# A change to a kernel

A Trainium2 kernel in Tile for eight cores. Each change is traced through the code before it is run; then its result is given, and at the end why.

## The inputs

From the reference program:

~~~python
kernel_name = 'mk_decoder_postln_d1_seqx_r4_2f5ab5'
~~~

The reference program's inputs, by name, type and shape, before any split over the cores:

~~~text
x: bfloat16 [8, 256, 256]
ctx_1024: bfloat16 [8, 256, 256]
L0_attn_Wq: bfloat16 [256, 256]
L0_attn_Wk: bfloat16 [256, 256]
L0_attn_Wv: bfloat16 [256, 256]
L0_attn_Wf: bfloat16 [256, 256]
L0_attn_g_norm_w: bfloat16 [64]
L0_attn_Wo: bfloat16 [256, 256]
L0_xattn_W_Q: bfloat16 [16, 256, 16]
L0_xattn_W_K: bfloat16 [16, 256, 16]
L0_xattn_W_V: bfloat16 [16, 256, 16]
L0_xattn_g_w: bfloat16 [256, 256]
L0_xattn_g_b: bfloat16 [256]
L0_xattn_out_w: bfloat16 [256, 256]
L0_xattn_out_b: bfloat16 [256]
L0_ffn_w1: bfloat16 [256, 1024]
L0_ffn_b1: bfloat16 [1024]
L0_ffn_w2: bfloat16 [1024, 256]
L0_ffn_b2: bfloat16 [256]
~~~

## The kernel

This version passes the check below.

~~~python
import numpy as np
import ml_dtypes
from concourse import mybir
BF = mybir.dt.bfloat16
F32 = mybir.dt.float32
AF = mybir.ActivationFunctionType
OP = mybir.AluOpType
AX = mybir.AxisListType
ID, DM, TRI = 0, 128, 512
NA = 640
CCAT, M64, BO64, BO16, BDM, ONE, EK = 0, 384, 448, 576, 704, 832, 960
NB = 1472
def input_shard_spec():
    b = (("core_a", "core_b", "hbm"), None, None)
    return {"x": b, "ctx_1024": b}
def _consts():
    a = np.zeros((128, NA), np.float32)
    c = np.zeros((128, NB), np.float32)
    i = np.arange(128)
    eye = np.eye(128, dtype=np.float32)
    ci, co = eye - 1.0 / 256, np.full((128, 128), -1.0 / 256, np.float32)
    a[:, ID:ID + 128] = eye
    le = (i[:, None] <= i[None, :]).astype(np.float32)
    half = (i[:, None] <= 63).astype(np.float32)
    d = [half - le, 1.0 - le, np.broadcast_to(half, (128, 128))]
    a[:, DM:DM + 384] = np.concatenate(d, 1) / 8.0
    a[:, TRI:TRI + 128] = le
    c[:, CCAT:CCAT + 384] = np.concatenate([ci, co, ci], 1)
    c[:, M64:M64 + 64] = ((i[:, None] % 64) <= np.arange(64)[None, :])
    c[:, BO64:BO64 + 128] = (i[:, None] // 64 == i[None, :] // 64) / 64.0
    c[:, BO16:BO16 + 128] = (i[:, None] // 16 == i[None, :] // 16) / 16.0
    c[:, BDM:BDM + 128] = (i[:, None] // 16 == i[None, :] // 16)
    c[:, ONE:ONE + 128] = 1.0 / 256
    dd = np.arange(256)
    c[:, EK:EK + 256] = (dd[None, :] == 2 * i[:, None])
    c[:, EK + 256:EK + 512] = (dd[None, :] == 2 * i[:, None] + 1)
    return a.astype(ml_dtypes.bfloat16), c.astype(ml_dtypes.bfloat16)
def _rope():
    p = np.arange(128)
    t = np.arange(256, dtype=np.float64)
    gam = 1.0 - np.exp(np.linspace(np.log(1.0 / 32.0), np.log(1.0 / 512.0), 16))
    base = (np.arange(0, 16, 2) + 0.4 * 16) / (1.4 * 16)
    inv = 1.0 / 10000.0 ** (np.arange(8) / 8.0)
    out = np.zeros((128, 4, 2, 256))
    for g in range(2):
        h = g * 8 + p // 16
        e = p % 16
        f = e // 2
        sgn = np.where(e % 2 == 0, -1.0, 1.0)
        ang = t[None, :] * inv[f][:, None]
        sc = base[f][:, None] ** ((t[None, :] - 128) / 512.0)
        dec = gam[h][:, None] ** (t[None, :] - 128)
        out[:, 0, g] = np.cos(ang) * sc * dec
        out[:, 1, g] = np.sin(ang) * sc * dec * sgn[:, None]
        out[:, 2, g] = np.cos(ang) / sc / dec
        out[:, 3, g] = np.sin(ang) / sc / dec * sgn[:, None]
    return out.reshape(128, 2048).astype(np.float32).astype(ml_dtypes.bfloat16)
def kernel(tc, ins, outs):
    nc = tc.nc
    out = outs[0]
    V, S, P, T = nc.vector, nc.scalar, nc.gpsimd, nc.tensor
    ca, cb = _consts()
    adram = nc.inline_tensor(ca, name="kconsta")
    bdram = nc.inline_tensor(cb, name="kconstb")
    rdram = nc.inline_tensor(_rope(), name="krope")
    with tc.sbuf_pool(name="sb", bufs=1) as sb, tc.psum_pool(name="ps", bufs=1) as ps:
        def tl(shape, dt, name):
            return sb.tile(shape, dt, name=name, tag=name)
        tags = {0: ("A", 3), 1: ("B", 3), 2: ("C", 1), 3: ("W", 1)}
        def pt(q, shape, dt=F32):
            tag, n = tags[q]
            return ps.tile(shape, dt, name="bk" + tag, tag=tag, bufs=n)
        def mm(o, l, r, st=True, sp=True, **kw):
            last[0] = T.matmul(o, l, r, start=st, stop=sp, **kw)
            return last[0]
        last = [None]
        def warm(n, cols=256):
            a = last[0]
            for _ in range(n):
                i = T.matmul(wp[:, 0:cols], wz[:, 0:128], wz[:, 0:cols], start=True, stop=True)
                after(i, a)
        def act(o, i, f, **kw):
            return S.activation(o, i, f, **kw)
        def tt(o, a, b, op, e=None):
            return (e or V).tensor_tensor(o, a, b, op)
        def after(late, *early):
            for e in early:
                tc.add_manual_dep(
                    late.ins, e.ins.name,
                    mybir.DependencyInfo(mybir.DependencyClass.NoSync, mybir.DependencyReason.DATA),
                    reason="activation table order")
        l_silu = S.preload_act_table(AF.Silu)
        def wload(eng, key, name, n=256):
            w = tl([128, 2, n], BF, name)
            eng.dma_start(out=w[:], in_=ins[key].rearrange("(p k) n -> p k n", k=2))
            return w
        Y = nc.sync
        wz = tl([128, 512], BF, "wz")
        V.memset(wz[:], 0.0)
        x_sb = tl([128, 2, 256], BF, "x_sb")
        Y.dma_start(out=x_sb[:], in_=ins["x"].rearrange("o (a p) d -> p (o a) d", p=128))
        cA = tl([128, NA], BF, "cA")
        S.dma_start(out=cA[:], in_=adram[:, :])
        Wq = wload(Y, "L0_attn_Wq", "Wq")
        Wk = wload(S, "L0_attn_Wk", "Wk")
        Wf = wload(Y, "L0_attn_Wf", "Wf")
        ctx_sb = tl([128, 2, 256], BF, "ctx_sb")
        S.dma_start(out=ctx_sb[:], in_=ins["ctx_1024"].rearrange("o (a p) d -> p (o a) d", p=128))
        def hload(eng, key, name):
            w = tl([128, 16, 2, 16], BF, name)
            eng.dma_start(out=w[:].rearrange("p h k e -> p h (k e)"), in_=ins[key].rearrange("h (p k) e -> p h (k e)", k=2))
            return w
        Xk0 = hload(Y, "L0_xattn_W_K", "Xk0")
        rope = tl([128, 4, 2, 256], BF, "rope")
        rview = rdram.rearrange("p (a g t) -> p a g t", a=4, g=2)
        Y.dma_start(out=rope[:, 2:4], in_=rview[:, 2:4])
        Xv = hload(Y, "L0_xattn_W_V", "Xv")
        Wv = wload(Y, "L0_attn_Wv", "Wv")
        cB = tl([128, NB], BF, "cB")
        Y.dma_start(out=cB[:], in_=bdram[:, :])
        Wo = tl([128, 2, 256], BF, "Wo")
        Y.dma_start(out=Wo[:], in_=ins["L0_attn_Wo"].rearrange("(a p) n -> p a n", p=128))
        Xq0 = hload(Y, "L0_xattn_W_Q", "Xq0")
        Y.dma_start(out=rope[:, 0:2], in_=rview[:, 0:2])
        gw = tl([128, 2, 256], BF, "gw")
        Y.dma_start(out=gw[:], in_=ins["L0_xattn_g_w"].rearrange("(a p) n -> p a n", p=128))
        ow = wload(Y, "L0_xattn_out_w", "ow")
        w1 = wload(Y, "L0_ffn_w1", "w1", 1024)
        w2 = tl([128, 8, 256], BF, "w2")
        Y.dma_start(out=w2[:], in_=ins["L0_ffn_w2"].rearrange("(a p) n -> p a n", p=128))
        ones = tl([128, 128], BF, "ones")
        P.memset(ones[:], 1.0)
        ident = cA[:, ID:ID + 128]
        tri = cA[:, TRI:TRI + 128]
        m64 = cB[:, M64:M64 + 64]
        bo64 = cB[:, BO64:BO64 + 128]
        bo16 = cB[:, BO16:BO16 + 128]
        bdm = cB[:, BDM:BDM + 128]
        one = cB[:, ONE:ONE + 128]
        def cmat(k, k2):
            return cB[:, CCAT:CCAT + 128] if k == k2 else cB[:, CCAT + 128:CCAT + 256]
        def transposed(src, o, s, q, eng=None):
            p = pt(q, [128, 2, 128], BF)
            for k in range(2):
                T.transpose(p[:, k], src[:, s, k::2], ident)
            return V.tensor_copy(o[:, :, s * 128:(s + 1) * 128], p[:])
        def ordered(w, name):
            r = tl([128, 2, 16, 16], BF, name)
            P.tensor_copy(r[:], w[:].rearrange("p h k e -> p k h e"))
            return r
        def swapped(w, name):
            r = tl([128, 2, 16, 16], BF, name)
            a = w[:].rearrange("p h k (i two) -> p k h i two", two=2)
            b = r[:].rearrange("p k h (i two) -> p k h i two", two=2)
            for k in range(2):
                P.tensor_copy(b[:, k, :, :, 0], a[:, k, :, :, 1])
                P.tensor_copy(b[:, k, :, :, 1], a[:, k, :, :, 0])
            return r
        Xk = ordered(Xk0, "Xk")
        Xks = swapped(Xk0, "Xks")
        xvt = tl([128, 16, 2, 8], F32, "xvt")
        tt(xvt[:], Xv[:, :, :, 0:8], Xv[:, :, :, 8:16], OP.add, P)
        for n in (4, 2, 1):
            tt(xvt[:, :, :, 0:n], xvt[:, :, :, 0:n], xvt[:, :, :, n:2 * n], OP.add, P)
        P.tensor_scalar(xvt[:, :, :, 0:1], xvt[:, :, :, 0:1], 1.0 / 16, None, OP.mult)
        Xvc = tl([128, 2, 16, 16], BF, "Xvc")
        for k in range(2):
            tt(Xvc[:, k], Xv[:, :, k], xvt[:, :, k, 0:1].broadcast_to([128, 16, 16]), OP.subtract, P)
        gn = tl([128, 1], BF, "gn")
        for q in range(2):
            P.dma_start(out=gn[q * 64:(q + 1) * 64, :], in_=ins["L0_attn_g_norm_w"].rearrange("(p o) -> p o", o=1))
        rows = tl([128, 1792], BF, "rows")
        P.memset(rows[:], 0.0)
        for key, lo, hi in (("L0_xattn_g_b", 0, 256), ("L0_ffn_b2", 512, 768),
                            ("L0_ffn_b1", 768, 1792)):
            P.dma_start(out=rows[0:1, lo:hi], in_=ins[key].rearrange("(o n) -> o n", o=1))
        obc = tl([128, 2], BF, "obc")
        P.dma_start(out=obc[:], in_=ins["L0_xattn_out_b"].rearrange("(p k) -> p k", k=2))
        Xq = ordered(Xq0, "Xq")
        Xqs = swapped(Xq0, "Xqs")
        gnf = tl([128, 1], F32, "gnf")
        P.tensor_copy(gnf[:], gn[:])
        def tree_mean(src, t, n):
            h = n // 2
            tt(t[..., 0:h], src[..., 0:h], src[..., h:n], OP.add, P)
            while h > 1:
                h //= 2
                tt(t[..., 0:h], t[..., 0:h], t[..., h:2 * h], OP.add, P)
            P.tensor_scalar(t[..., 0:1], t[..., 0:1], 1.0 / n, None, OP.mult)
        wm = tl([128, 2, 128], F32, "wm")
        tree_mean(Wo, wm, 256)
        vps = []
        for s in range(2):
            vp = tl([128, 2, 8, 2, 16], BF, f"vp{s}")
            P.memset(vp[:], 0.0)
            vps.append(vp)
        C = range(2)
        TS = [slice(c * 128, (c + 1) * 128) for c in C]
        xT = tl([128, 2, 256], BF, "xT")
        wp = pt(3, [128, 512])
        for _ in range(6):
            mm(wp[:], wz[:, 0:128], wz[:])
        for c in C:
            xT_dve = transposed(x_sb, xT, c, c)
        qk, v_, f8, s_, aa = [None] * 2, [None] * 2, [None] * 2, [None] * 2, [None] * 2
        silu_i = []
        for c in C:
            zq = pt(c, [128, 4, 128])
            for j, W in enumerate((Wq, Wk)):
                for hp in range(2):
                    for k in range(2):
                        mm(zq[:, 2 * j + hp], W[:, k, hp * 128:(hp + 1) * 128], xT[:, k, TS[c]], k == 0, k == 1)
            qk[c] = tl([128, 4, 128], BF, f"qk{c}")
            i = act(qk[c][:].rearrange("p a t -> p (a t)"), zq[:].rearrange("p a t -> p (a t)"), AF.Silu)
            after(i, l_silu)
            silu_i.append(i)
        l_le = S.preload_act_table_set("natural_log_exp_and_others")
        after(l_le, *silu_i)
        zf = [None] * 2
        for c in C:
            z = zf[c] = pt(c, [128, 256])
            for k in range(2):
                a_pe = mm(z[:], xT[:, k, TS[c]], Wf[:, k, :], k == 0, k == 1)
            warm(3)
            aa[c] = tl([128, 256], F32, f"fa{c}")
            act(aa[c][:], z[:], AF.Abs)
        for c in C:
            a, z = aa[c], zf[c]
            after(act(a[:], a[:], AF.Exp, scale=-1.0), l_le)
            act(a[:], a[:], AF.Ln, bias=1.0)
            f8[c] = tl([128, 256], BF, f"f8{c}")
            V.scalar_tensor_tensor(f8[c][:], z[:], 0.0, a[:], OP.min, OP.subtract)
            ge = tl([128, 256], F32, f"ge{c}")
            act(ge[:], f8[c][:], AF.Exp, scale=0.125)
            s_[c] = tl([128, 256], F32, f"s{c}")
            a_dve = V.tensor_scalar(s_[c][:], ge[:], -1.0, 1.0, OP.mult, OP.add)
        with tc.issue_after(a_pe.ins), tc.issue_after(xT_dve.ins):
            cT = tl([128, 2, 256], BF, "cT")
            for s in C:
                transposed(ctx_sb, cT, s, 2)
            kh = tl([128, 2, 256], BF, "kh")
            kht = tl([128, 2, 256], BF, "kht")
            for j, ww in enumerate((Xk, Xks)):
                p = pt(2, [128, 2, 256])
                wv = ww[:].rearrange("p k h e -> p k (h e)")
                for g in range(2):
                    for k in range(2):
                        mm(p[:, g], wv[:, k, g * 128:(g + 1) * 128], cT[:, k], k == 0, k == 1)
                k_dve = tt((kh if j == 0 else kht)[:], p[:], rope[:, 2 + j], OP.mult)
            tt(kh[:], kh[:], kht[:], OP.add)
        def dmat(i):
            return cA[:, DM + 128 * i:DM + 128 * (i + 1)]
        E_, St, StT = [None] * 2, [None] * 2, [None] * 2
        def decay(c):
            A = pt(c, [128, c + 1, 256])
            if c == 0:
                mm(A[:, 0], dmat(0), f8[0][:])
            else:
                mm(A[:, 0], dmat(1), f8[0][:], True, False)
                mm(A[:, 0], dmat(2), f8[1][:], False, True)
                mm(A[:, 1], dmat(0), f8[1][:])
            warm(3)
            X = tl([128, c + 1, 256], F32, f"X{c}")
            act(X[:], A[:], AF.Exp)
            E = E_[c] = tl([128, 256], F32, f"E{c}")
            act(E[:], A[:, c], AF.Exp, scale=-1.0)
            W = St[c] = tl([128, c + 1, 256], BF, f"St{c}")
            for j in range(c + 1):
                tt(W[:, j], X[:, j], s_[j][:], OP.mult)
        for c in C:
            decay(c)
        def values(c):
            pv = pt(c, [128, 256])
            for k in range(2):
                mm(pv[:], xT[:, k, TS[c]], Wv[:, k, :], k == 0, k == 1)
            v_[c] = tl([128, 256], BF, f"v{c}")
            act(v_[c][:], pv[:], AF.Copy)
        def st_transposed(c):
            p = pt(c, [128, 2 * (c + 1), 128], BF)
            for j in range(c + 1):
                for hp in range(2):
                    T.transpose(p[:, 2 * j + hp], St[c][:, j, hp * 128:(hp + 1) * 128], ident)
            WT = StT[c] = tl([128, 2 * (c + 1), 128], BF, f"StT{c}")
            act(WT[:], p[:], AF.Copy)
        s2_dve, s2_pe = [None], [None]
        def causal_scores(c, lhs, rhs, scale, name):
            res = []
            for par in range(2):
                pr = slice(par * 64, par * 64 + 64)
                p = pt(c, [128, 2, c + 1, 128])
                for hp in range(2):
                    for j in range(c + 1):
                        s2_pe[0] = mm(p[:, hp, j], lhs(j, hp)[pr], rhs(hp)[pr])
                if par == 1:
                    warm(3)
                r = tl([128, 2, c + 1, 128], BF, f"{name}{c}{par}")
                s2_dve[0] = V.scalar_tensor_tensor(
                    r[:, :, c], p[:, :, c], scale, tri.unsqueeze(1).broadcast_to([128, 2, 128]),
                    OP.mult, OP.mult)
                if c == 1:
                    act(r[:, :, 0], p[:, :, 0], AF.Copy, scale=scale)
                res.append(r)
            return res
        D = (1, 0)
        sc = {c: causal_scores(c, lambda j, hp: qk[j][:, 2 + hp], lambda hp: qk[c][:, hp], 0.125, "sc") for c in D}
        sc_pe = s2_pe[0]
        for c in D:
            st_transposed(c)
            values(c)
        L_, Z_, PT = [None] * 2, [None] * 2, [None] * 2
        for c in D:
            U = pt(c, [128, 256])
            for h in range(4):
                hp, par = h // 2, h % 2
                for j in range(c + 1):
                    mm(U[:, h * 64:(h + 1) * 64], sc[c][par][:, hp, j], St[c][:, j, h * 64:(h + 1) * 64], j == 0, j == c)
            warm(3)
            L = L_[c] = tl([128, 256], F32, f"L{c}")
            tt(L[:], U[:], E_[c][:], OP.mult)
            mx = tl([128, 4], F32, f"mx{c}")
            L4 = L[:].rearrange("p (h m) -> p h m", h=4)
            V.tensor_reduce(mx[:], L4, AX.X, OP.max)
            tt(L4, L4, mx[:].unsqueeze(2).broadcast_to([128, 4, 64]), OP.subtract)
            act(L[:], L[:], AF.Exp)
        for c in D:
            L4 = L_[c][:].rearrange("p (h m) -> p h m", h=4)
            Pt = tl([128, 256], BF, f"Pt{c}")
            tt(Pt[:], L_[c][:], E_[c][:], OP.mult)
            p = pt(c, [128, 2, 128], BF)
            for hp in range(2):
                T.transpose(p[:, hp], Pt[:, hp * 128:(hp + 1) * 128], ident)
            warm(3)
            PT[c] = tl([128, 2, 128], BF, f"PT{c}")
            act(PT[c][:], p[:], AF.Copy)
            Z = tl([128, 4], F32, f"Z{c}")
            V.tensor_reduce(Z[:], L4, AX.X, OP.add)
            V.scalar_tensor_tensor(Z[:], Z[:], 1e-5, Z[:], OP.mult, OP.mult)
            zhl = tl([128, 2, 4], BF, f"zhl{c}")
            P.tensor_copy(zhl[:, 0], Z[:])
            tt(zhl[:, 1], Z[:], zhl[:, 0], OP.subtract, P)
            Z_[c] = tl([128, 2, 4, 64], BF, f"Z2{c}")
            P.tensor_copy(Z_[c][:], zhl[:].unsqueeze(3).broadcast_to([128, 2, 4, 64]))
        s2 = {c: causal_scores(c, lambda j, hp: StT[c][:, 2 * j + hp], lambda hp: PT[c][:, hp], 1.0, "s2") for c in D}
        a2_dve = s2_dve[0]
        with tc.issue_after(sc_pe.ins):
            gwT = tl([128, 2, 256], BF, "gwT")
            p = pt(2, [128, 2, 2, 128], BF)
            for k in range(2):
                for g in range(2):
                    T.transpose(p[:, k, g], gw[:, g, k::2], ident)
            act(gwT[:], p[:].rearrange("p k g d -> p k (g d)"), AF.Copy)
            owT = tl([128, 2, 256], BF, "owT")
            p = pt(2, [128, 2, 256])
            for g in range(2):
                for k in range(2):
                    mm(p[:, g], ow[:, k, g * 128:(g + 1) * 128], cB[:, CCAT + 128 * k:CCAT + 128 * k + 256], k == 0, k == 1)
            act(owT[:], p[:], AF.Copy)
            p = pt(2, [128, 256])
            for k in range(2):
                mm(p[0:1], obc[:, k:k + 1], cB[:, CCAT + 128 * k:CCAT + 128 * k + 256], k == 0, k == 1)
            act(rows[0:1, 256:512], p[0:1], AF.Copy)
        with tc.issue_after(a_pe.ins), tc.issue_after(a_dve.ins):
            par = tl([128, 2], F32, "par")
            V.tensor_reduce(
                par[:], cB[:, BDM:BDM + 128].rearrange("p (r two e) -> p two r e", two=2, e=16)[:, :, :, 0], AX.X, OP.add)
            kpar = []
            for j in range(2):
                kp = tl([128, 2, 256], BF, f"kp{j}")
                V.tensor_scalar(kp[:], kh[:], par[:, j:j + 1], None, OP.mult)
                kpar.append(kp)
            xv = []
            kN = tl([128, 2, 256], BF, "kN")
            for s in C:
                ts = TS[s]
                p = pt(2, [128, 256])
                for k in range(2):
                    mm(p[:], cT[:, k, ts], Xvc[:, k].rearrange("p h e -> p (h e)"), k == 0, k == 1)
                vp = vps[s]
                vv = tl([128, 256], BF, f"xv{s}")
                act(vv[:], p[:], AF.Copy)
                pr = vv[:].rearrange("p (r two e) -> p r two e", two=2, e=16)
                for j in range(2):
                    P.tensor_copy(vp[:, j, :, j], pr[:, :, j])
                xv.append((vv, vp))
                pk = pt(2, [128, 2, 128], BF)
                for g in range(2):
                    T.transpose(pk[:, g], kh[:, g, ts], ident)
                act(kN[:, s], pk[:].rearrange("p g e -> p (g e)"), AF.Copy)
            stt = []
            for c in range(1, 4):
                p = pt(2, [128, 2, 128])
                for g in range(2):
                    gs = slice(g * 128, (g + 1) * 128)
                    n = (c + 1) // 2
                    for s in range(n):
                        r = slice(0, 64) if (s + 1) * 2 > c else slice(0, 128)
                        mm(p[:, g], kN[r, s, gs], xv[s][0][r, gs], s == 0, s == n - 1)
                st = tl([128, 2, 128], BF, f"st{c}")
                tt(st[:], p[:], bdm.unsqueeze(1).broadcast_to([128, 2, 128]), OP.mult)
                stt.append(st)
        with tc.issue_after(a2_dve.ins):
            Woc = tl([128, 2, 256], BF, "Woc")
            for hp in range(2):
                V.tensor_scalar(Woc[:, hp], Wo[:, hp], wm[:, hp, 0:1], gnf[:], OP.subtract, OP.mult)
        on_ = [None] * 2
        for c in D:
            o = pt(c, [128, 2, 128])
            for hp in range(2):
                for par in range(2):
                    h = 2 * hp + par
                    for j in range(c + 1):
                        mm(o[par * 64:par * 64 + 64, hp], v_[j][:, h * 64:(h + 1) * 64], s2[c][par][:, hp, j], j == 0, j == c)
            warm(3)
            sq = tl([128, 256], BF, f"osq{c}")
            of = o[:].rearrange("p a t -> p (a t)")
            act(sq[:], of, AF.Square)
            ss = pt(c, [128, 256])
            for hp in range(2):
                hs = slice(hp * 128, hp * 128 + 128)
                for n in range(2):
                    mm(ss[:, hs], Z_[c][:, n, 2 * hp:2 * hp + 2].rearrange("p a v -> p (a v)"), ident, n == 0, False)
                mm(ss[:, hs], bo64, sq[:, hs], False, True)
            warm(3)
            r = tl([128, 256], F32, f"or{c}")
            act(r[:], ss[:], AF.Ln)
            act(r[:], r[:], AF.Exp, scale=-0.5)
            on = on_[c] = tl([128, 2, 128], BF, f"on{c}")
            tt(on[:].rearrange("p a t -> p (a t)"), of, r[:], OP.mult)
        def norm_T(c, y, name):
            warm(3)
            sq = tl([128, 2, 128], BF, name + "sq")
            act(sq[:], y[:], AF.Square)
            var = pt(c, [128, 128])
            for k in range(2):
                mm(var[:], one, sq[:, k], k == 0, k == 1)
            warm(3)
            r = tl([128, 128], F32, name + "r")
            act(r[:], var[:], AF.Ln, bias=1e-5)
            i = act(r[:], r[:], AF.Exp, scale=-0.5)
            o = tl([128, 2, 128], BF, name + "o")
            tt(o[:], y[:], r[:].unsqueeze(1).broadcast_to([128, 2, 128]), OP.mult)
            return o, i
        x1 = [None] * 2
        for c in D:
            y = pt(c, [128, 2, 128])
            for k in range(2):
                for k2 in range(2):
                    mm(y[:, k], cmat(k, k2), xT[:, k2, TS[c]], k2 == 0, False)
                for hp in range(2):
                    mm(y[:, k], Woc[:, hp, k::2], on_[c][:, hp], False, hp == 1)
            x1[c], _ = norm_T(c, y, f"n1{c}")
        qh, gate = [None] * 2, [None] * 2
        for c in D:
            qh[c] = tl([128, 2, 128], BF, f"qh{c}")
            tmp = tl([128, 2, 128], BF, f"qt{c}")
            for j, ww in enumerate((Xq, Xqs)):
                p = pt(c, [128, 2, 128])
                wv = ww[:].rearrange("p k h e -> p k (h e)")
                for g in range(2):
                    for k in range(2):
                        mm(p[:, g], wv[:, k, g * 128:(g + 1) * 128], x1[c][:, k], k == 0, k == 1)
                tt((qh[c] if j == 0 else tmp)[:], p[:], rope[:, j, :, TS[c]], OP.mult)
            tt(qh[c][:], qh[c][:], tmp[:], OP.add)
        for c in D:
            pg = pt(c, [128, 2, 128])
            for g in range(2):
                mm(pg[:, g], rows[:, g * 128:(g + 1) * 128], ones[:], True, False)
                for k in range(2):
                    mm(pg[:, g], gwT[:, k, g * 128:(g + 1) * 128], x1[c][:, k], False, k == 1)
            pgf = pg[:].rearrange("p g t -> p (g t)")
            warm(3)
            zc = tl([128, 256], F32, f"xg{c}")
            act(zc[:], pgf, AF.Relu, bias=40.0)
            act(zc[:], zc[:], AF.Exp, scale=-1.0, bias=40.0)
            act(zc[:], zc[:], AF.Ln, bias=1.0)
            act(zc[:], zc[:], AF.Exp, scale=-1.0)
            gate[c] = tl([128, 2, 128], BF, f"gate{c}")
            tt(gate[c][:].rearrange("p g t -> p (g t)"), pgf, zc[:], OP.mult)
        sims = [[], []]
        for c in D:
            for r in range(4):
                rs = slice(32 * r, 32 * r + 32)
                p = pt(c, [128, 4, 64])
                for g in range(2):
                    for j in range(2):
                        for ch in range(2):
                            cs = slice(c * 128 + ch * 64, c * 128 + ch * 64 + 64)
                            mm(p[ch * 64:ch * 64 + 64, 2 * g + j], kpar[j][rs, g, cs],
                               qh[c][rs, g, ch * 64:ch * 64 + 64], tile_position=(32 * r, 64 * ch))
                m = tl([128, 4, 64], BF, f"sim{c}{r}")
                tt(m[:], p[:], m64.unsqueeze(1).broadcast_to([128, 4, 64]), OP.mult)
                sims[c].append(m)
        x2, ln2 = [None] * 2, []
        for c in D:
            rt = tl([128, 2, 128], BF, f"rt{c}")
            rsq = tl([128, 2, 128], BF, f"rsq{c}")
            for ch in range(2):
                n = 2 * c + ch
                hs = slice(ch * 64, ch * 64 + 64)
                p = pt(c, [128, 2, 64])
                for g in range(2):
                    if n > 0:
                        mm(p[:, g], stt[n - 1][:, g], qh[c][:, g, hs], True, False)
                    for r in range(4):
                        for j in range(2):
                            mm(p[32 * r:32 * r + 32, g],
                               xv[c][1][hs, j, 4 * g + r].rearrange("p a e -> p (a e)"),
                               sims[c][r][hs, 2 * g + j],
                               n == 0 and j == 0, j == 1, tile_position=(64 * ch, 32 * r))
                act(rsq[:, :, hs], p[:], AF.Square)
                tt(rt[:, :, hs], p[:], gate[c][:, :, hs], OP.mult)
            ss = pt(c, [128, 256])
            mm(ss[:], bo16, rsq[:].rearrange("p g t -> p (g t)"))
            warm(3)
            rr = tl([128, 256], F32, f"rrl{c}")
            act(rr[:], ss[:], AF.Ln, bias=1e-5)
            rb = tl([128, 256], BF, f"rr{c}")
            act(rb[:], rr[:], AF.Exp, scale=-0.5)
            rg = tl([128, 2, 128], BF, f"rg{c}")
            tt(rg[:].rearrange("p g t -> p (g t)"), rt[:].rearrange("p g t -> p (g t)"), rb[:], OP.mult)
            y = pt(c, [128, 2, 128])
            for k in range(2):
                mm(y[:, k], rows[:, 256 + 128 * k:384 + 128 * k], ones[:], True, False)
                for k2 in range(2):
                    mm(y[:, k], cmat(k, k2), x1[c][:, k2], False, False)
                for g in range(2):
                    mm(y[:, k], owT[:, g, k * 128:(k + 1) * 128], rg[:, g], False, g == 1)
            x2[c], i = norm_T(c, y, f"n2{c}")
            ln2.append(i)
        l_ge = S.preload_act_table(AF.Gelu)
        after(l_ge, *ln2)
        ys, hTs, gel = [None] * 2, [None] * 2, []
        for c in D:
            hT = hTs[c] = tl([128, 8, 128], BF, f"hT{c}")
            for half in range(2):
                p = pt(c, [128, 4, 128])
                for f in range(4):
                    ff = half * 4 + f
                    mm(p[:, f], rows[:, 768 + ff * 128:768 + (ff + 1) * 128], ones[:], True, False)
                    for k in range(2):
                        mm(p[:, f], w1[:, k, ff * 128:(ff + 1) * 128], x2[c][:, k], False, k == 1)
                warm(3)
                i = act(hT[:, half * 4:half * 4 + 4], p[:], AF.Gelu)
                after(i, l_ge)
                gel.append(i)
        for c in D:
            hT = hTs[c]
            y = ys[c] = pt(c, [128, 256])
            mm(y[:], ones[:], rows[:, 512:768], True, False)
            for k in range(2):
                mm(y[:], x2[c][:, k], cB[:, EK + 256 * k:EK + 256 * k + 256], False, False)
            for f in range(8):
                mm(y[:], hT[:, f], w2[:, f], False, f == 7)
        l_le2 = S.preload_act_table_set("natural_log_exp_and_others")
        after(l_le2, *gel)
        mine = tl([128, 2, 256], BF, "mine")
        every = tl([128, 8, 2, 256], BF, "every")
        for c in D:
            y = ys[c]
            bs = tl([128, 6], F32, f"bs{c}")
            V.bn_stats(bs[:], y[:])
            mv = tl([128, 2], F32, f"mv{c}")
            V.bn_aggr(mv[:], bs[:])
            rs = tl([128, 1], F32, f"rs{c}")
            after(act(rs[:], mv[:, 1:2], AF.Ln, bias=1e-5), l_le2)
            act(rs[:], rs[:], AF.Exp, scale=-0.5)
            V.tensor_scalar(mine[:, c], y[:], mv[:, 0:1], rs[:], OP.subtract, OP.mult)
        with tc.collective(replica_groups=[list(range(8))], shared_outs=[every[:]], sems=1) as cc:
            (recv,) = cc.sems
            inc = cc.remote_dma_broadcast_einops(
                every[:].rearrange("p r a d -> p r (a d)"), mine[:].rearrange("p a d -> p (a d)"),
                remote_sem=recv, repeat="R p f -> S p R f")
            cc.wait_inc(recv, inc, acquire=[every[:]])
        for h in range(2):
            (nc.sync if h == 0 else S).dma_start(
                out=out[h * 4:h * 4 + 4].rearrange("r (a p) d -> p r a d", p=128), in_=every[:, h * 4:h * 4 + 4])
~~~

## The check

Each version is built for the chip and then run in the instruction-level simulator with its race detector on. The run must end, and the outputs must be finite and agree with the reference within bounds. A version can fail by a data race, a semaphore race, a deadlock, NaN or inf, wrong values, a read of memory that it has not written, or a refusal by the build. The simulator fills memory that was never written with NaN and refuses most reads of bytes that still belong to an earlier tile. Tile gives a tile its slot at its first write; tiles of one tag take their slots in the order in which the code first writes them, while other ready work may be reordered; a deadlock over slots is found when the kernel is built.

## Change 1, to the kernel above

~~~diff
--- before.py
+++ after.py
@@ -66,7 +66,7 @@
     with tc.sbuf_pool(name="sb", bufs=1) as sb, tc.psum_pool(name="ps", bufs=1) as ps:
         def tl(shape, dt, name):
             return sb.tile(shape, dt, name=name, tag=name)
-        tags = {0: ("A", 3), 1: ("B", 3), 2: ("C", 1), 3: ("W", 1)}
+        tags = {0: ("A", 3), 1: ("B", 3), 2: ("C", 3), 3: ("W", 1)}
         def pt(q, shape, dt=F32):
             tag, n = tags[q]
             return ps.tile(shape, dt, name="bk" + tag, tag=tag, bufs=n)
@@ -197,9 +197,9 @@
         C = range(2)
         TS = [slice(c * 128, (c + 1) * 128) for c in C]
         xT = tl([128, 2, 256], BF, "xT")
-        wp = pt(3, [128, 512])
-        for _ in range(6):
-            mm(wp[:], wz[:, 0:128], wz[:])
+        wp = pt(3, [128, 256])
+        for _ in range(11):
+            mm(wp[:], wz[:, 0:128], wz[:, 0:256])
         for c in C:
             xT_dve = transposed(x_sb, xT, c, c)
         qk, v_, f8, s_, aa = [None] * 2, [None] * 2, [None] * 2, [None] * 2, [None] * 2
@@ -241,12 +241,12 @@
             kh = tl([128, 2, 256], BF, "kh")
             kht = tl([128, 2, 256], BF, "kht")
             for j, ww in enumerate((Xk, Xks)):
-                p = pt(2, [128, 2, 256])
                 wv = ww[:].rearrange("p k h e -> p k (h e)")
                 for g in range(2):
+                    p = pt(2, [128, 256])
                     for k in range(2):
-                        mm(p[:, g], wv[:, k, g * 128:(g + 1) * 128], cT[:, k], k == 0, k == 1)
-                k_dve = tt((kh if j == 0 else kht)[:], p[:], rope[:, 2 + j], OP.mult)
+                        a_k = mm(p[:], wv[:, k, g * 128:(g + 1) * 128], cT[:, k], k == 0, k == 1)
+                    tt((kh if j == 0 else kht)[:, g], p[:], rope[:, 2 + j, g], OP.mult)
             tt(kh[:], kh[:], kht[:], OP.add)
         def dmat(i):
             return cA[:, DM + 128 * i:DM + 128 * (i + 1)]
@@ -350,11 +350,11 @@
                     T.transpose(p[:, k, g], gw[:, g, k::2], ident)
             act(gwT[:], p[:].rearrange("p k g d -> p k (g d)"), AF.Copy)
             owT = tl([128, 2, 256], BF, "owT")
-            p = pt(2, [128, 2, 256])
             for g in range(2):
+                p = pt(2, [128, 256])
                 for k in range(2):
-                    mm(p[:, g], ow[:, k, g * 128:(g + 1) * 128], cB[:, CCAT + 128 * k:CCAT + 128 * k + 256], k == 0, k == 1)
-            act(owT[:], p[:], AF.Copy)
+                    mm(p[:], ow[:, k, g * 128:(g + 1) * 128], cB[:, CCAT + 128 * k:CCAT + 128 * k + 256], k == 0, k == 1)
+                act(owT[:, g], p[:], AF.Copy)
             p = pt(2, [128, 256])
             for k in range(2):
                 mm(p[0:1], obc[:, k:k + 1], cB[:, CCAT + 128 * k:CCAT + 128 * k + 256], k == 0, k == 1)
~~~

### Trace

1. The hunks in order.
   - `tags`: tag "C" goes from `bufs=1` to `bufs=3` in the PSUM pool.
   - `wp`: shape `[128, 512]` F32 becomes `[128, 256]` F32 under tag "W"; six 512-column matmuls become eleven 256-column ones.
   - `kh`/`kht`: one `[128, 2, 256]` tile of tag "C" per `j` becomes one `[128, 256]` tile per `(j, g)`; the product is written per `g`; `a_k` is a new name and `k_dve` goes.
   - `owT`: one `[128, 2, 256]` tile becomes two `[128, 256]` tiles, each evacuated by its own Copy.

2. PSUM space. Tags share slots sized to the largest tile of the tag, and PSUM is padded to one bank (2 KiB). Is any tile above a bank? Tag A/B: `zq` is 4*128*4 = 2048 bytes; `A` for c=1 is 2*256*4 = 2048; `causal_scores` for c=1 is 2*2*128*4 = 2048; `y` for the FFN is 1024. So each slot is one bank. A has 3 and B has 3, which makes 6 banks.
   Tag C: the largest tile in the new version is sought. `transposed` is `[128,2,128]` BF, 512 bytes; `[128,256]` F32, 1024; `gwT` is `[128,2,2,128]` BF, 1024; `pk` is 512; the `stt` tile is `[128,2,128]` F32, 1024. So the largest is 1024 bytes.
   Tag W: `wp` is now 256*4 = 1024 bytes.

3. Do the slots fit? If every slot is padded to a bank, the count is 3 + 3 + 3 + 1 = 10 banks of 2 KiB, that is 20480 bytes per partition. The Trainium skill gives 8 banks, 16 KiB per partition. Before the change the count was 3 + 3 + 1 + 1 = 8 banks, exactly full. The change adds two slots to C and removes none.

4. Could the smaller tiles share a bank? The edits shrink precisely the two oversized C tiles and `wp` to 1024 bytes, as if half-bank slots were intended: C at 3*1024 = 3072 and W at 1024 sum to 4096 bytes, which with 6*2048 = 12288 gives 16384 bytes, exactly 16 KiB. So under unpadded slots the sum fits to the byte, and under padded slots it is 20480 and does not. Which rule holds is the deciding point. The statement for the pool is explicit: "SBUF padded to 32×128B; PSUM padded to one bank". A second statement is that two live tiles never share a bank. Both point to padding, and nothing printed turns it off: neither `ps.tile(shape, dt, name="bk" + tag, tag=tag, bufs=n)` nor `tc.psum_pool(name="ps", bufs=1)` passes a padding option.

5. If slots were half banks, would the rest hold? Two of the four C/W slots would share a bank, so a bank pair such as C0+C1 and C2+W. A `start=True` matmul clears the written bits over the whole 2 KiB bank on the quadrants it writes, by the Trainium skill's PSUM page, and leaves the data. Take `kh` tile (0,0) in C0: k=0 start, k=1 accumulate, both on TensorE. If a `warm` matmul into `wp` in the neighbouring half issued between k=0 and k=1 of a C2 tile, the C2 bits would be cleared and the k=1 product would overwrite the k=0 partial sum. The manual dependency orders `warm` only after `last[0]`, and other ready work may be reordered, so this would be possible; likewise engines reading one half while TensorE writes the other would need bank-level ordering. That branch therefore carries its own hazard, but it needs the build to place half-bank slots first.

6. Indices of `wp`. `warm` writes `wp[:, 0:cols]` with `cols=256`, and no call passes another value; this equals the new width. The first loop writes `wp[:]`, 256 columns, from `wz[:, 0:256]`, in a `wz` of 512 columns. Shapes agree: stationary 128 columns, moving 256. `wp` is never read by another engine, so its values do not matter.

7. The `kh` loop. For j=0, g=0: `p` is `[128,256]`, `mm(p[:], wv[:, k, 0:128], cT[:, k], ...)` for k=0 with start and k=1 with stop; then `tt(kh[:, 0], p[:], rope[:, 2, 0], OP.mult)`, where `rope[:, 2, 0]` is `[128,256]` of `[128,4,2,256]`. The other trips are j=0 g=1, j=1 g=0 and j=1 g=1 with `rope[:, 3, 1]` last. Together they write both halves of `kh` and `kht` before `tt(kh[:], kh[:], kht[:], OP.add)` reads them whole. One PSUM input per VectorE instruction, the other in SBUF, is allowed. `rope[:, 2:4]` is loaded early by its DMA. `k_dve` is used nowhere else in the printed kernel; `a_k` is assigned and never used, which is harmless.

8. The `owT` loop. For g=0: accumulate k=0,1 into `p[:]` from `cB` windows starting at 0 and 128, each 256 wide, within `CCAT`'s 384; then `act(owT[:, 0], p[:], AF.Copy)`. For g=1 likewise. `owT` is fully written before its reads in `y`. The next `p = pt(2, [128, 256])` writes only `p[0:1]` and reads back `p[0:1]`, so no unwritten data is read.

9. Slot order for tag C. Each C tile's readers follow its writes closely in the code, and extra slots only relax the waiting, so no new slot cycle arises from the split.

10. Weighing. The arithmetic of the split loops is sound: no shape, index or unwritten read goes wrong. The fault met first is the space one in step 3: ten one-bank slots against eight banks, after a version that already filled all eight. It is met at the build, on every schedule, provided the bank padding is as stated. The alternative, half-bank slots filling exactly 16384 bytes, is what the edits seem designed for, and remains a residual doubt; on that branch step 5's bit clearing would threaten wrong values. The forecast is a refusal by the build for lack of PSUM space.

Verdict before the run: the build refuses it (chance of passing: 13 in 100).

### Result

The version was refused by the build.

~~~text
ValueError: Not enough space for pool "ps" with 20 kb per partition, max_allocated=0 in MemoryType.PSUM. There was 8 banks left
Pool allocated at kernel.py:79
~~~

## Trying a fix

Step 3 found it: pool "ps" asks for 3 + 3 + 3 + 1 padded banks, the message's 20 kb, against "8 banks left". Keeping C at three requires two banks elsewhere; A and B never need more than two live tiles, such as `o` and `ss`, so each yields one.

~~~diff
--- before.py
+++ after.py
@@ -67,5 +67,5 @@
         def tl(shape, dt, name):
             return sb.tile(shape, dt, name=name, tag=name)
-        tags = {0: ("A", 3), 1: ("B", 3), 2: ("C", 3), 3: ("W", 1)}
+        tags = {0: ("A", 2), 1: ("B", 2), 2: ("C", 3), 3: ("W", 1)}
         def pt(q, shape, dt=F32):
             tag, n = tags[q]
~~~

The pool now asks for 2 + 2 + 3 + 1 = 8 banks, exactly 16 KiB. The new risk is a slot deadlock in A or B. The largest overlaps are `o` with `ss` and `y` with `var`, two tiles each; every later tile follows the last reader of an older one in the code, and the manual dependencies all point backwards. A hidden fault in the split loops is unlikely, since their shapes and indices agree. Chance of passing: 93 in 100.

The patched version passed the check.

The run confirms that eight one-bank slots fit and that two slots each for A and B build without a deadlock; it tested neither the split loops nor the warm-up hunk alone, and the patched version was not run on a chip. The patch cures the fault and keeps C at three. It gives up the third slot of A and of B, and with it some room for overlap there. Setting C back to `("C", 1)` would also free two banks.

## Why change 1 failed

The deciding rule is Tile's: each PSUM slot is padded to one whole bank, so cutting a tile to 1024 bytes frees nothing. The limit of 8 banks comes from the Trainium skill's PSUM page. Before the change, one slot each for C and W kept the pool exactly within that limit.

On a chip. The build refuses this version, so no program exists and nothing reaches a chip.

The trace in hindsight. The forecast fault is the one reported. Steps 2 and 3 decided it; step 4 backed it with the padding rule.

One phrase is loose: step 4 says the edits shrink "the two oversized C tiles". Those tiles were 2\*256\*4 = 2048 bytes, exactly one bank, so they were too large only for the half-bank slot that step 4 supposes. The verdict does not rest on it.

The doubt left open in steps 4 and 10, that half-bank slots might sum to 16384 bytes, is settled by the size in the refusal. Step 5's hazard was conditional on half-bank slots and does not arise, in the failing version or in the patched version, where each slot still has a bank to itself.

To carry over. When a change raises `bufs` of a PSUM tag, adds a tag or enlarges a tag's largest tile, count slots times whole banks over all tags against eight. Shrinking tiles below a bank frees none, while fewer slots or fewer tags do.
